# A change to a kernel

A Trainium2 kernel in raw Bass. Each change is traced through the code before it is run; then its result is given, and at the end why.

## The inputs

The reference program's inputs, by name, type and shape:

~~~text
x: float32 [64, 64, 256]
cond_512: float32 [64, 128]
itok_BxS_0_999: int32 [64, 64]
itok_BxS_0_4: int32 [64, 64]
cond_64: float32 [64, 64]
fside_Bx32_0: float32 [64, 32]
mask_BxS_ik0: int32 [64, 64]
L0_cond_down_project: float32 [256, 64]
L0_cond_down_gamma: float32 [128, 64]
L0_cond_down_beta: float32 [128, 64]
L0_cond_up_project: float32 [64, 256]
L0_cond_up_gamma: float32 [128, 256]
L0_cond_up_beta: float32 [128, 256]
L1_cond_W_dec: float32 [128, 7710]
L1_cond_b_dec: float32 [7710]
L1_cond_V: float32 [30, 256]
L2_cond_k_aff_w: float32 [256, 128]
L2_cond_k_aff_b: float32 [256]
L2_cond_k_w: float32 [256, 256]
L2_cond_k_b: float32 [256]
L2_cond_o_aff_w: float32 [256, 128]
L2_cond_o_aff_b: float32 [256]
L2_cond_o_w: float32 [256, 256]
L2_cond_o_b: float32 [256]
L3_cond_pw_g: float32 [250, 256]
L3_cond_pw_b: float32 [250, 256]
L3_cond_cp_g: float32 [5, 256]
L3_cond_cp_b: float32 [5, 256]
L3_cond_tm_g: float32 [5, 256]
L3_cond_tm_b: float32 [5, 256]
L3_cond_ms_g: float32 [3, 256]
L3_cond_ms_b: float32 [3, 256]
L3_cond_mem_W1: float32 [128, 256]
L3_cond_mem_b1: float32 [256]
L3_cond_mem_W2: float32 [256, 256]
L3_cond_mem_b2: float32 [256]
L3_cond_mem_g: float32 [256]
L3_cond_mem_be: float32 [256]
L3_cond_noi_W1: float32 [64, 256]
L3_cond_noi_b1: float32 [256]
L3_cond_noi_W2: float32 [256, 256]
L3_cond_noi_b2: float32 [256]
L3_cond_noi_g: float32 [256]
L3_cond_noi_be: float32 [256]
L3_cond_res_W1: float32 [32, 256]
L3_cond_res_b1: float32 [256]
L3_cond_res_W2: float32 [256, 256]
L3_cond_res_b2: float32 [256]
L3_cond_res_g: float32 [256]
L3_cond_res_be: float32 [256]
L3_cond_int_W1: float32 [1536, 256]
L3_cond_int_b1: float32 [256]
L3_cond_int_W2: float32 [256, 256]
L3_cond_int_b2: float32 [256]
L3_cond_int_g: float32 [256]
L3_cond_int_be: float32 [256]
L3_cond_aw: float32 [6]
~~~

## The kernel

This version passes the check below. Parts that the changes do not touch are left out, as marked.

~~~python
from contextlib import ExitStack
import concourse.bass as bass
from concourse import mybir
F32 = mybir.dt.float32
BF16 = mybir.dt.bfloat16
I32 = mybir.dt.int32
ALU = mybir.AluOpType
ACT = mybir.ActivationFunctionType
AX = mybir.AxisListType
B, S, D = 64, 64, 256
CB = 8
N = CB * S
NC = B // CB
NT = N // 128
NH, HD = 16, 16
H0 = 64
K1 = 30
# ... lines 18 to 20 left out
SH = S // 2
MLPS = ("mem", "noi", "res")
def build(nc, t, out):
    ctx = ExitStack()
    with ctx:
        def sb(name, shape, dt=F32):
            return ctx.enter_context(nc.sbuf_tensor(name, shape, dt))
        def sem(name):
            return ctx.enter_context(nc.semaphore(name))
# ... lines 30 to 40 left out
        u_last = sb("u_last", [K1, B])
        v1 = sb("v1", [K1, D])
        kwT = sb("kwT", [128, 2, D])
# ... lines 44 to 51 left out
        last_gb = sb("last_gb", [128, 2, D])
# ... lines 53 to 55 left out
        bd = sb("bd", [128, 2, SH, 128])
        w_dec = bd[:, :, :, :].rearrange("p h s c -> p (h s c)")[:, 0:K1 * (D + 1)].rearrange("p (k i) -> p k i", k=K1)
        ownrow = sb("ownrow", [128, CB])
# ... lines 59 to 64 left out
        x0 = sb("x0", [128, 2, N])
        u_chunk = sb("u_chunk", [128, 2, CB, 32])
        u1 = sb("u1", [K1, N])
        ys = sb("ys", [128, 2, N])
# ... lines 69 to 75 stand in the diff
        zs = sb("zs", [128, 2, 32])
        rz = sb("rz", [128, 2, 32])
        et = sb("et", [128, 2, 16, 48])
        osb = sb("osb", [128, 2, 512])
        gtm = sb("gtm", [128, 2, N])
        av = sb("av", [128, NH, S])
        attnT = sb("attnT", [128, 2, N])
        tT = sb("tT", [128, 2, N])
        tmp_o, th = tT, tT
        x1r = sb("x1r", [128, 2, N])
        x2T = sb("x2T", [128, 2, N])
        x2k = sb("x2k", [128, NT, D])
# ... lines 88 to 91 left out
        xn = sb("xn", [128, NT, D])
        h1 = sb("h1", [128, NT, D])
        pwgb = sb("pwgb", [128, NT, 2 * D])
        xnT = sb("xnT", [128, 2, N])
# ... lines 96 to 100 left out
        yn = h1
# ... lines 102 to 139 left out
        pp = ctx.enter_context(nc.psum_tensor("pp", [128, 4 * 512], F32))
        ph = ctx.enter_context(nc.psum_tensor("ph", [128, 1024], F32))
        pk = ctx.enter_context(nc.psum_tensor("pk", [128, 1024], F32))
        P01, P23 = pp[:, 0:1024], pp[:, 1024:2048]
        P0, P1, P2 = pp[:, 0:512], pp[:, 512:1024], pp[:, 1024:1536]
        kv_dram = nc.dram_tensor("kv_dram", [HD, NH, CB, S], F32, kind="Internal").ap()
        av_dram = nc.dram_tensor("av_dram", [CB, NH, HD, S], F32, kind="Internal").ap()
        u_dram = nc.dram_tensor("u_dram", [128, 2, B * 32], F32, kind="Internal").ap()
        x1_dram = nc.dram_tensor("x1_dram", [128, NC, 2 * N], F32, kind="Internal").ap()
        s_cond = sem("conditioning_loaded"); s_load = sem("layers_loaded"); s_late = sem("late_loads"); s_wdec = [sem("w_dec_half0"), sem("w_dec_half1")]
        s_const = sem("constants_set"); s_tab = sem("tables_moved")
        s_settled = sem("settled")
        ps_par = sem("ps_params"); ps_u = sem("ps_u_parts"); ps_mh = sem("ps_mlp_hidden")
        ps_ss = sem("ps_demod_sums"); ps_h2 = sem("ps_mlp_out"); ps_vT = sem("ps_mlp_out_T"); ps_vec = sem("ps_vec")
        ps_tb = sem("ps_table_shifts")
        vs_par = sem("vs_params"); vs_sq = sem("vs_squares"); vs_ss = sem("vs_demod_sums"); vs_aw = sem("vs_aw")
        vs_w1 = sem("vs_w1_scaled"); vs_mlp = sem("vs_mlp_hidden"); vs_u = sem("vs_u"); d_usave = sem("u_saved")
        d_u = sem("u_chunk_loaded"); vs_mv = sem("vs_mlp_variance")
        vs_vec = sem("vs_mlp_out"); vs_vT = sem("vs_mlp_out_T"); vs_row = sem("vs_vec_rows")
        vs_parts = sem("vs_parts"); vs_seq = sem("vs_seq"); vs_last = sem("vs_setup_done")
        vs_last_u = sem("vs_u_last")
        as_aw = sem("as_aw_exp"); as_mx = sem("as_mlp_pre"); as_mth = sem("as_mlp_tanh")
        gs_dem = sem("gs_demod"); gs_rs = sem("gs_mlp_rstd"); g_pw = sem("g_pw_now")
        d_x = sem("x_loaded"); d_x1w = sem("x1_stored"); d_x1r = sem("x1_back")
        d_kvw = sem("kx_stored"); d_kt = sem("keys_loaded"); d_vt = sem("values_loaded"); d_ow = sem("av_stored"); d_or = sem("attnT_loaded")
        d_idx = sem("indices_loaded"); d_pw = [sem(f"pw_gathered{i}") for i in range(NT)]; d_out = sem("out_stored")
        p_xT = sem("p_xT"); p_down = sem("p_down"); p_db = sem("p_db"); p_up = sem("p_up"); p_ub = sem("p_ub")
        p_u = sem("p_u"); p_v1 = sem("p_v1"); p_kx = sem("p_kx"); p_s = sem("p_scores")
        p_eT = sem("p_weights_T"); p_av = sem("p_av"); p_back = sem("p_av_back"); p_o = sem("p_o"); p_x2k = sem("p_x2k"); p_xnT = sem("p_xnT"); p_tg = sem("p_tm_gain")
# ... lines 169 to 175 stand in the diff
        a_xnT = sem("a_xnT"); a_hnT = sem("a_hnT"); a_th = sem("a_th")
        v_t1 = sem("v_t1"); v_row_in = sem("v_row_in"); v_t2 = sem("v_t2"); v_max = sem("v_max")
        v_row_mid = sem("v_row_mid"); v_up = sem("v_up"); v_x0a = sem("v_x0a")
        v_x0 = sem("v_x0"); v_u1 = sem("v_u1"); v_x1 = sem("v_x1"); v_ys = sem("v_ys"); v_kx = sem("v_kx")
        v_o = sem("v_o"); v_x2 = sem("v_x2"); v_bn = [sem(f"v_bn{i}") for i in range(3)]
        v_mv = [sem(f"v_mv{i}") for i in range(3)]; v_xn = sem("v_xn"); v_h1a = sem("v_h1a"); v_h1 = sem("v_h1")
        v_hn = sem("v_hn"); v_tT = sem("v_tT"); v_sT = sem("v_sT"); v_hT = sem("v_hT"); v_hid = sem("v_hid")
        v_rz = sem("v_rz"); v_yn = sem("v_yn"); v_yg = sem("v_yg")
        g_oh = sem("g_onehot"); g_ind = sem("g_ind"); g_ao = sem("g_ao")
        g_ve = [sem(f"g_ve{i}") for i in range(3)]; g_rs = [sem(f"g_rstd{i}") for i in range(3)]
        g_x2b = sem("g_x2b"); g_y = sem("g_y")
        def after(eng, s, c, n=1):
            if c < 0:
                return
            eng.wait_ge(s, (c + 1) * n)
        def settled(eng):
            eng.sem_inc(s_settled, 1)
        def per_batch(ap, rows_, c):
            return ap[:, c * CB:c * CB + CB].unsqueeze(2).to_broadcast([rows_, CB, S])
        def per_batch2(ap, c):
            return ap[:, :, c * CB:c * CB + CB].unsqueeze(3).to_broadcast([128, 2, CB, S])
        def by_batch(ap):
            return ap.rearrange("p (b s) -> p b s", s=S)
        def by_batch2(ap):
            return ap.rearrange("p a (b s) -> p a b s", s=S)
        def halves(ap):
            return ap.rearrange("p (a n) -> p a n", a=2)
        def first(c):
            return c == 0
# ... lines 205 to 215 left out
        late_loads = (
# ... lines 217 to 224 left out
            (last_gb[:, :, :], t["last_gb"].broadcast_to([128, 2, D])))
        COND, LAYERS, LATE = 16 * len(cond_loads), 16 * len(layer_loads), 16 * len(late_loads)
        @block.sync
        def _(sp):
# ... lines 229 to 232 left out
                sp.dma_start(w_dec[:, :, 128 * f:128 + f * (D - 127)],
                             t["w_dec"][:, :, 128 * f:128 + f * (D - 127)]).then_inc(s_wdec[f], 16)
            for dst, src in layer_loads:
# ... lines 236 to 242 stand in the diff
                             ).then_inc(d_usave, 16)
            sp.wait_ge(d_usave, 64)
            def small_tables():
                sp.wait_ge(vs_parts, 1)
                for s in range(3):
                    sp.dma_start(tables[5 * s:5 * s + 5, :], parts5[:, s, :] if s < 2 else parts5l
                                 ).then_inc(s_tab, 16)
                    sp.dma_start(tables[15 + 3 * s:18 + 3 * s, :], parts3[:, s, :] if s < 2 else parts3l
                                 ).then_inc(s_tab, 16)
                    sp.dma_start(b2_parts[s:s + 1, :], b2p[:, s, :]).then_inc(s_tab, 16)
            def step(n, a, v, d, e):
                if a is not None:
                    after(sp, p_u, a - 1)
                    sp.dma_start(u_chunk[:, :, :, :].rearrange("p i b k -> p i (b k)"),
                                 u_dram[:, :, a * CB * 32:(a + 1) * CB * 32]).then_inc(d_u, 16)
                if d is not None:
                    after(sp, d_x1w, d, 16)
                    after(sp, v_x2, d - 1, 2)
                    sp.dma_start(x1r[:, :, :].rearrange("p a n -> p (a n)"), x1_dram[:, d, :]).then_inc(d_x1r, 16)
# ... lines 262 to 264 left out
                if v is not None:
                    after(sp, g_oh, v - 1)
                    sp.dma_start(idx_rows[0:15, :], t["c_idx"][0:1, v * N:v * N + N].broadcast_to([15, N])
# ... lines 268 to 273 stand in the diff
                    after(sp, d_or, v - 1, 32)
                    for b in range(CB):
# ... lines 276 to 283 stand in the diff
                    for f in range(2):
# ... lines 285 to 307 stand in the diff
                    small_tables()
            sp.wait_ge(d_out, 16 * NC)
            sp.wait_ge(d_x1w, 16 * NC)
            sp.wait_ge(d_kvw, 32 * NC)
            sp.wait_ge(d_ow, 16 * CB * NC)
        @block.gpsimd
        def _(gp):
            gp.memset(neghalf[:, :], -0.5).then_inc(s_const, 1)
# ... lines 316 to 330 stand in the diff
            def rsqrt(i, c):
                after(gp, v_mv[i], c, NT)
                settled(gp)
                gp.tensor_scalar(ve[:, i, :], mv[:, i, :, 1], LN_EPS, None, ALU.add).then_inc(g_ve[i], 1)
                after(gp, g_ve[i], c)
                gp.tensor_tensor(rstd[:, i, :], ve[:, i, :], neghalf[:, 0:NT], ALU.pow).then_inc(g_rs[i], 1)
            def step(n, a, v, d, e):
                if e is not None:
                    rsqrt(2, e)
                if d is not None:
                    after(gp, d_or, d, 32)
                    gp.tensor_tensor(by_batch2(attnT[:, :, :]), by_batch2(attnT[:, :, :]),
                                     per_batch2(style[:, 1, :, :], d), ALU.mult).then_inc(g_ao, 1)
# ... lines 344 to 349 left out
                    if first(d):
                        gp.wait_ge(s_tab, 9 * 16)
                    gp.tensor_copy(by_batch(ind[:, :]), per_batch(batch_eye[0:B, :], B, d)).then_inc(g_ind, 1)
                if e is not None:
                    after(gp, v_yg, e)
                    after(gp, g_x2b, e)
                    gp.tensor_tensor(yn[:, :, :], yn[:, :, :], x2k[:, :, :], ALU.add).then_inc(g_y, 1)
                    after(gp, g_y, e)
                    gp.dma_start(out[:, e * NT:e * NT + NT, :], yn[:, :, :]).then_inc(d_out, 16)
# ... lines 359 to 392 left out
        def _(pe):
            mm, tr = pe.matmul, pe.transpose
# ... lines 395 to 435 left out
            def networks_out():
                pe.wait_ge(vs_mlp, 1)
                pe.wait_ge(vs_u, 8)
                for m, name in enumerate(MLPS):
                    for k in range(2):
                        ins = mm(ph[0:B, 256 * m:256 * m + 256], mx[:, m, k, :], mw2[name][:, k, :],
                                 start=(k == 0), stop=(k == 1))
                ins.then_inc(ps_h2, 1)
# ... lines 444 to 464 left out
            def proj(dst, w, x, s):
                for o in range(2):
                    for k in range(2):
                        ins = mm(dst[:, 512 * o:512 * o + 512], w[:, k, 128 * o:128 * o + 128], x[:, k, :],
                                 start=(k == 0), stop=(k == 1))
                ins.then_inc(s, 1)
            def scores(h, v):
                pe.wait_ge(a_bk, 16 * v + 8 * h + 8)
                after(pe, a_av, v - 1, 2)
                for i in range(4):
                    for pair in range(2):
                        for r in range(4):
# ... lines 477 to 483 stand in the diff
                pe.wait_ge(v_p, 2 * v + h + 1)
                for i in range(4):
                    o = 512 * h + 128 * i
                    ins = tr(pk[:, o:o + 128], es[:, h, 128 * i:128 * i + 128], ident[:, :])
                ins.then_inc(p_eT, 1)
            def values(h, v):
                pe.wait_ge(a_et, 2 * v + h + 1)
                pe.wait_ge(a_bv, 16 * v + 8 * h + 8)
                for i in range(4):
                    for pair in range(2):
                        for r in range(4):
                            s = 8 * i + 2 * r + pair
                            o = 512 * h + 128 * i
                            ins = mm(pk[32 * r:32 * r + 32, o:o + 128],
                                     et[:, h, 4 * i + r, 16 * pair:16 * pair + 32], bd[:, h, s, :],
                                     start=(i == 0 and pair == 0), stop=(i == 3 and pair == 1), skip_group_check=True)
                ins.then_inc(p_av, 1)
            def values_back(h, v):
                pe.wait_ge(a_osb, 2 * v + h + 1)
                for i in range(4):
                    o = 512 * h + 128 * i
                    ins = tr(pk[:, o:o + 128], osb[:, h, 128 * i:128 * i + 128], ident[:, :])
                ins.then_inc(p_back, 1)
            def down_shift(a):
                after(pe, v_row_in, a)
                settled(pe)
                mm(P1[0:H0, :], db_rows[64:128, :], row_in, start=True, stop=True).then_inc(p_db, 1)
# ... lines 511 to 515 left out
            def hidden(k0, x, s, start=False, stop=False):
                for o in range(2):
                    for k in range(2):
                        ins = mm(ph[:, 512 * o:512 * o + 512], w1[:, k0 + k, 128 * o:128 * o + 128], x[:, k, :],
                                 start=start and k == 0, stop=stop and k == 1, skip_group_check=True)
                ins.then_inc(s, 1)
# ... lines 522 to 527 left out
            def step(n, a, v, d, e):
                last = min(n, NC - 1)
                if a is not None:
# ... lines 531 to 535 left out
                    turn(P23, xin, p_xT)
                if first(a):
                    first_factor(0)
# ... lines 539 to 554 stand in the diff
                        ins = mm(P0, w_down[:, k, :], xT[:, k, :], start=(k == 0), stop=(k == 1))
# ... lines 556 to 563 stand in the diff
                        o = ph[:, D * j:D * j + D]
                        for k in range(2):
                            mm(o, hid[:, k, 128 * j:128 * j + 128], w2[:, k, :], start=(k == 0), stop=False)
                        ins = mm(o, ones3[:, :], b2_parts[:, :], start=False, stop=True)
                        if j == 0 and a is not None:
                            down_shift(a)
# ... lines 570 to 575 stand in the diff
                        mm(P23[:, 512 * o:512 * o + 512], w_up[:, 128 * o:128 * o + 128], act0,
                           start=True, stop=True)
                    mm(P0[64:128, :], w_up[:, D:D + H0], act0, start=True, stop=True).then_inc(p_up, 1)
# ... lines 579 to 585 stand in the diff
                    for o in range(2):
                        ins = mm(P01[:, 512 * o:512 * o + 512], ub_rows[64:128, 128 * o:128 * o + 128], row_mid,
                                 start=True, stop=True)
                    ins.then_inc(p_ub, 1)
                if first(a):
# ... lines 591 to 598 stand in the diff
                    if first(d):
# ... lines 600 to 606 stand in the diff
                    after(pe, v_kx, last if a is None else a - 1)
                    after(pe, a_hnT, d - 1)
                    for j in range(NT):
                        for f in range(2):
                            q = D * j + 128 * f
# ... lines 612 to 637 stand in the diff
                        ins = mm(P01[:, 512 * o:512 * o + 512], v1[:, 128 * o:128 * o + 128], u1[:, :],
                                 start=True, stop=True)
# ... lines 640 to 645 stand in the diff
                        q = 3 * D + 128 * o
                        mm(ph[:, 512 * o:512 * o + 512], tables[:, q:q + 128], onehot[:, :], start=False, stop=False,
                           skip_group_check=True)
                    after(pe, g_ind, d)
                    for o in range(2):
                        mm(ph[:, 512 * o:512 * o + 512], vec_rows[:, 128 * o:128 * o + 128], ind[:, :],
                           start=False, stop=False, skip_group_check=True)
                    after(pe, v_xn, d, NT)
                    if a is not None:
                        after(pe, v_x1, a)
# ... lines 656 to 669 stand in the diff
                        after(pe, v_kx, a)
                    else:
                        after(pe, a_x2k, d)
                    gain(P23, 2 * D, p_sg)
                    after(pe, v_sT, d)
                    hidden(10, xnT, p_hs)
                    after(pe, v_hn, d, NT)
                    turn(P23, h1, p_hnT)
                    after(pe, a_xnT, d)
                    gain(P01, 0, p_cg)
# ... lines 680 to 682 left out
        def _(act):
            fn = act.activation
            def networks():
                act.wait_ge(vs_aw, 2)
                fn(awx[:, 0:6], aw, ACT.Exp).then_inc(as_aw, 1)
                act.wait_ge(ps_mh, 1)
                for m in range(3):
                    for a in range(2):
                        q = 64 * (2 * m + a)
                        fn(mx[:, m, a, :], pk[:, q:q + 64], ACT.Identity, bias=cols[:, 8 + 2 * m + a:9 + 2 * m + a]
# ... lines 693 to 719 stand in the diff
                fn(es[:, h, :], es[:, h, :], ACT.Exp, scale=SCALE).then_inc(a_ex, 1)
            def weights_out(h, v):
                act.wait_ge(p_eT, 2 * v + h + 1)
# ... lines 723 to 729 stand in the diff
            def outputs(h, v):
                act.wait_ge(p_av, 2 * v + h + 1)
                if v > 0:
                    act.wait_ge(p_back, 2 * v - 1 + h)
                fn(osb[:, h, :], pk[:, 512 * h:512 * h + 512], ACT.Copy).then_inc(a_osb, 1)
            def outputs_back(h, v):
                act.wait_ge(p_back, 2 * v + h + 1)
                if h == 0:
                    after(act, d_ow, v - 1, 16 * CB)
                fn(av[:, :, SH * h:SH * h + SH], pk[:, 512 * h:512 * h + 512].rearrange("p (s j) -> p j s", j=NH),
                   ACT.Copy).then_inc(a_av, 1)
            def step(n, a, v, d, e):
# ... lines 742 to 792 stand in the diff
        @block.vector
        def _(ve_):
            tt, ts, stt, cp = ve_.tensor_tensor, ve_.tensor_scalar, ve_.scalar_tensor_tensor, ve_.tensor_copy
# ... lines 796 to 802 left out
            cp(dg[:, :], ph[0:H0, 0:64])
# ... lines 804 to 809 left out
            cp(ub_rows[64:128, :], ph[64:128, 576:832]).then_inc(vs_par, 1)
            ve_.wait_ge(vs_par, 1)
            tt(style2, style[:, :, :, :], style[:, :, :, :], ALU.mult).then_inc(vs_sq, 1)
            ve_.wait_ge(s_load, LAYERS)
            def own_rows():
                ve_.reduce_sum(ownrow[:, :], ident[:, :].rearrange("p (b x) -> p b x", b=CB), AX.X).then_inc(v_own, 1)
            def first_factor(i):
# ... lines 817 to 819 left out
                for j in range(2):
                    tt(u_piece[2 * (i // 2) + j][:, :, k0:k1], src[:, 32 * j:32 * j + 32, :],
                       bdec[:, i // 2, k0:k1].unsqueeze(1).to_broadcast([128, 32, k1 - k0]), ALU.add
                       ).then_inc(vs_u, 1)
            def last_feature():
                ts(u_last[:, :], ph[0:K1, 896:960], bdec_last, None, ALU.add).then_inc(vs_last_u, 1)
# ... lines 826 to 882 left out
            def moments(i, src, c):
                for j in range(NT):
                    ve_.bn_stats(stats[:, i, j, :], src[:, j, :]).then_inc(v_bn[i], 1)
                after(ve_, v_bn[i], c, NT)
                settled(ve_)
                for j in range(NT):
                    ve_.bn_aggr(mv[:, i, j, :], stats[:, i, j, :]).then_inc(v_mv[i], 1)
            def normalise(i, dst, src, c, s):
                after(ve_, v_mv[i], c, NT)
                after(ve_, g_rs[i], c)
                for j in range(NT):
                    ts(dst[:, j, :], src[:, j, :], mv[:, i, j, 0:1], rstd[:, i, j:j + 1], ALU.subtract, ALU.mult
                       ).then_inc(s, 1)
            def shift(h, v):
                ve_.wait_ge(p_s, 2 * v + h + 1)
                if v > 0:
                    ve_.wait_ge(p_eT, 2 * v - 1 + h)
                sc = pk[:, 512 * h:512 * h + 512].rearrange("p (q j) -> p q j", j=NH)
                ve_.tensor_reduce(nm[:, h, :], sc, AX.X, ALU.max, negate=True).then_inc(v_max, 1)
                ve_.wait_ge(v_max, 2 * v + h + 1)
                tt(es[:, h, :].rearrange("p (q j) -> p q j", j=NH), sc,
                   nm[:, h, :].unsqueeze(2).to_broadcast([128, 32, NH]), ALU.add).then_inc(v_sub, 1)
            def quotients(h, v):
                ve_.wait_ge(a_ex, 2 * v + h + 1)
                w = es[:, h, :].rearrange("p (q j) -> p q j", j=NH)
                ve_.reduce_sum(zs[:, h, :], w, AX.X).then_inc(v_sum, 1)
                ve_.wait_ge(v_sum, 2 * v + h + 1)
                ve_.reciprocal(rz[:, h, :], zs[:, h, :]).then_inc(v_rz, 1)
                ve_.wait_ge(v_rz, 2 * v + h + 1)
                tt(w, w, rz[:, h, :].unsqueeze(2).to_broadcast([128, 32, NH]), ALU.mult).then_inc(v_p, 1)
            def step(n, a, v, d, e):
                if first(a):
                    first_factor(0)
                if e is not None:
                    after(ve_, a_th, e)
                    after(ve_, p_y, e - 1)
                    stt(hid[:, :, :], th[:, :, :], 1.0, halves(ph[:, :]), ALU.add, ALU.mult).then_inc(v_hid, 1)
                if a is not None:
                    after(ve_, p_down, a)
                    after(ve_, a_act0, a - 1)
                    tt(by_batch(row_in), by_batch(P0[64:128, :]),
                       per_batch(batch_eye[64:128, :], 64, a), ALU.mult).then_inc(v_row_in, 1)
                    tt(by_batch(t1), by_batch(P0[0:H0, :]), per_batch(dg[:, :], H0, a), ALU.mult
# ... lines 926 to 957 stand in the diff
                    squares()
                    first_factor(2)
                if a is not None:
# ... lines 961 to 970 stand in the diff
                        ve_.wait_ge(s_tab, 9 * 16)
                    tt(by_batch2(tmp_o[:, :, :]), by_batch2(halves(ph[:, :])), per_batch2(demod[:, 1, :, :], d),
                       ALU.mult).then_inc(v_o, 1)
                    after(ve_, v_o, d)
                    after(ve_, d_x1r, d, 16)
# ... lines 976 to 985 stand in the diff
                    demod_sums()
# ... lines 987 to 994 stand in the diff
                    tt(x1[:, :, :], x0[:, :, :], halves(P01), ALU.add).then_inc(v_x1, 1)
                    after(ve_, v_x1, a)
                    tt(by_batch2(ys[:, :, :]), by_batch2(x1[:, :, :]), per_batch2(style[:, 0, :, :], a), ALU.mult
                       ).then_inc(v_ys, 1)
# ... lines 999 to 1014 stand in the diff
                    after(ve_, gs_dem, a)
                    if first(a):
                        ve_.wait_ge(d_usave, 64)
                    tt(by_batch2(kx[:, :, :]), by_batch2(halves(P23)), per_batch2(demod[:, 0, :, :], a), ALU.mult
                       ).then_inc(v_kx, 1)
                if first(a):
# ... lines 1021 to 1032 stand in the diff
            for n in STEPS:
                step(n, *roles(n))
def kernel(**inputs):
# ... lines 1036 to 1042 left out
    kperm = lambda a: a.reshape(NH, HD, -1).transpose(1, 0, 2).reshape(D, -1)
# ... lines 1044 to 1082 left out
~~~

## The check

Each version is built for the chip and then run in the instruction-level simulator with its race detector on. The run must end, and the outputs must be finite and agree with the reference within bounds. A version can fail by a data race, a semaphore race, a deadlock, NaN or inf, wrong values, a read of memory that it has not written, or a refusal by the build. The simulator fills memory that was never written with NaN and refuses most reads of bytes that still belong to an earlier tile.

## Change 1, to the kernel above

~~~diff
--- before.py
+++ after.py
@@ -69,7 +69,9 @@
         x1 = sb("x1", [128, 2, N])
         kx = sb("kx", [128, 2, N])
         kxb = sb("kxb", [128, 2, N])
-        kt = sb("kt", [128, 48, S])
+        kt = sb("kt", [128, NH, S])
+        kc = sb("kc", [128, S // 2, 48])
+        vc = sb("vc", [128, S, HD])
         vt = sb("vt", [128, HD, S])
         nm = sb("nm", [128, 2, 32])
         es = sb("es", [128, 2, 512])
@@ -169,7 +171,7 @@
         p_sg = sem("p_ms_gain"); p_cg = sem("p_cp_gain"); p_hnT = sem("p_hnT"); p_hx = sem("p_hid_x")
         p_ht = sem("p_hid_t"); p_hs = sem("p_hid_s"); p_hid = sem("p_hid"); p_y = sem("p_y")
         a_xT = sem("a_xT"); a_act0 = sem("a_act0"); a_ex = sem("a_ex"); a_kxb = sem("a_kxb")
-        a_bk = sem("a_key_blocks"); a_bv = sem("a_value_blocks"); a_et = sem("a_weights_T"); a_osb = sem("a_osb")
+        a_kc = sem("a_keys_turned"); a_vc = sem("a_values_turned"); a_bk = sem("a_key_blocks"); a_bv = sem("a_value_blocks"); a_et = sem("a_weights_T"); a_osb = sem("a_osb")
         a_av = sem("a_av"); a_gtm = sem("a_gtm")
         v_own = sem("v_own_rows"); v_sub = sem("v_shifted"); v_sum = sem("v_sums"); v_p = sem("v_weights")
         a_x2k = sem("a_x2k")
@@ -236,7 +238,7 @@
                 sp.dma_start(dst, src).then_inc(s_load, 16)
             for dst, src in late_loads:
                 sp.dma_start(dst, src).then_inc(s_late, 16)
-            sp.wait_ge(s_const, 14)
+            sp.wait_ge(s_const, 13)
             for i in range(4):
                 sp.wait_ge(vs_u, 4 * (i // 2) + 4)
                 sp.dma_start(u_dram[:, i // 2, 1024 * (i % 2):1024 * (i % 2) + 1024], u_pieces[i]
@@ -268,6 +270,19 @@
                                  ).then_inc(d_idx, 16)
                     sp.dma_start(idx_rows[15:24, :], t["m_idx"][0:1, v * N:v * N + N].broadcast_to([9, N])
                                  ).then_inc(d_idx, 16)
+                if a is not None:
+                    after(sp, v_x1, a)
+                    sp.dma_start(x1_dram[:, a, :], x1[:, :, :].rearrange("p a n -> p (a n)")).then_inc(d_x1w, 16)
+                    after(sp, a_kxb, a, 2)
+                    after(sp, d_vt, a - 1, 16 * CB)
+                    after(sp, d_kt, a - 1, 16 * CB)
+                    for f in range(2):
+                        sp.dma_start(kv_dram[8 * f:8 * f + 8].rearrange("d h b s -> (d h) (b s)"), kxb[:, f, :]
+                                     ).then_inc(d_kvw, 16)
+                    after(sp, d_kvw, a, 32)
+                    after(sp, a_kc, a - 1, 2)
+                    for b in range(CB):
+                        sp.dma_start(kt[16 * b:16 * b + 16, :, :], kv_dram[:, :, b, :]).then_inc(d_kt, 16)
                 if v is not None:
                     after(sp, a_av, v, 2)
                     settled(sp)
@@ -276,8 +291,10 @@
                         sp.dma_start(av_dram[b].rearrange("h d s -> d h s"), av[16 * b:16 * b + 16, :, :]
                                      ).then_inc(d_ow, 16)
                 if a is not None:
-                    after(sp, v_x1, a)
-                    sp.dma_start(x1_dram[:, a, :], x1[:, :, :].rearrange("p a n -> p (a n)")).then_inc(d_x1w, 16)
+                    after(sp, a_vc, a - 1, 2)
+                    for b in range(CB):
+                        sp.dma_start(vt[16 * b:16 * b + 16, :, :], kv_dram[:, :, b, :].rearrange("d h s -> h d s")
+                                     ).then_inc(d_vt, 16)
                 if v is not None:
                     after(sp, d_ow, v, 16 * CB)
                     after(sp, p_o, v - 1)
@@ -285,23 +302,6 @@
                         sp.dma_start(attnT[:, f, :].rearrange("p (b s) -> p b s", s=S),
                                      av_dram[:, 8 * f:8 * f + 8, :, :].rearrange("b h d s -> (h d) b s")
                                      ).then_inc(d_or, 16)
-                if a is not None:
-                    after(sp, a_kxb, a, 2)
-                    after(sp, d_vt, a - 1, 16 * CB)
-                    after(sp, d_kt, a - 1, 16 * CB)
-                    for f in range(2):
-                        sp.dma_start(kv_dram[8 * f:8 * f + 8].rearrange("d h b s -> (d h) (b s)"), kxb[:, f, :]
-                                     ).then_inc(d_kvw, 16)
-                    if first(a):
-                        sp.wait_ge(s_const, 14)
-                    after(sp, d_kvw, a, 32)
-                    after(sp, p_s, a - 1, 2)
-                    for b in range(CB):
-                        sp.dma_start(kt[16 * b:16 * b + 16, NH:2 * NH, :], kv_dram[:, :, b, :]).then_inc(d_kt, 16)
-                    after(sp, a_bv, a - 1, 16)
-                    for b in range(CB):
-                        sp.dma_start(vt[16 * b:16 * b + 16, :, :], kv_dram[:, :, b, :].rearrange("d h s -> h d s")
-                                     ).then_inc(d_vt, 16)
             for n in STEPS:
                 step(n, *roles(n))
                 if n == 1:
@@ -316,15 +316,14 @@
             gp.memset(w_down[:, :, H0:128], 1.0).then_inc(s_const, 1)
             gp.memset(w_up[:, D:D + H0], 1.0).then_inc(s_const, 1)
             gp.memset(ones3[:, :], 1.0).then_inc(s_const, 1)
-            gp.memset(kt[:, 0:NH, :], 0.0).then_inc(s_const, 1)
-            gp.memset(kt[:, 2 * NH:48, :], 0.0).then_inc(s_const, 1)
+            gp.memset(kc[:, :, 16:32], 0.0).then_inc(s_const, 1)
             for h in range(2):
                 gp.memset(et[:, h, :, 16:32], 0.0).then_inc(s_const, 1)
             gp.memset(src5[:, 2 * D:3 * D], 0.0).then_inc(s_const, 1)
             gp.memset(src3[:, 0:2 * D], 0.0).then_inc(s_const, 1)
             for i in range(4):
                 gp.memset(u_piece[i][:, :, K1:32], 0.0).then_inc(s_const, 1)
-            gp.wait_ge(s_const, 14)
+            gp.wait_ge(s_const, 13)
             def networks():
                 gp.wait_ge(vs_mv, 1)
                 gp.tensor_tensor(rstd[0:B, 0, 0:3], ve[0:B, 0, 0:3], neghalf[0:B, 0:3], ALU.pow).then_inc(gs_rs, 1)
@@ -477,7 +476,7 @@
                             s = 8 * i + 2 * r + pair
                             o = 512 * h + 128 * i
                             ins = mm(pk[32 * r:32 * r + 32, o:o + 128],
-                                     kt[:, NH - NH * pair:3 * NH - NH * pair, SH * h + s], bd[:, h, s, :],
+                                     kc[:, (SH * h + s) // 2, 16 * pair:16 * pair + 32], bd[:, h, s, :],
                                      start=(i == 0 and pair == 0), stop=(i == 3 and pair == 1), skip_group_check=True)
                 ins.then_inc(p_s, 1)
             def weights_turn(h, v):
@@ -539,16 +538,10 @@
                 if e is not None:
                     after(pe, v_hT, e)
                     hidden(0, hnT, p_hid, stop=True)
-                if v is not None:
-                    if first(v):
-                        pe.wait_ge(s_const, 14)
-                    if d is not None:
-                        after(pe, a_gtm, d - 1)
-                    scores(0, v)
                 if a is not None:
                     if first(a):
                         pe.wait_ge(s_load, LAYERS)
-                        pe.wait_ge(s_const, 14)
+                        pe.wait_ge(s_const, 13)
                     after(pe, a_xT, a)
                     after(pe, v_hT, a - 3)
                     for k in range(2):
@@ -556,8 +549,6 @@
                     ins.then_inc(p_down, 1)
                 if first(a):
                     first_factor(1)
-                if v is not None:
-                    scores(1, v)
                 if e is not None:
                     after(pe, v_hid, e)
                     for j in range(NT):
@@ -570,6 +561,12 @@
                     ins.then_inc(p_y, 1)
                 elif a is not None:
                     down_shift(a)
+                if v is not None:
+                    if first(v):
+                        pe.wait_ge(s_const, 13)
+                    if d is not None:
+                        after(pe, a_gtm, d - 1)
+                    scores(0, v)
                 if a is not None:
                     after(pe, a_act0, a)
                     for o in range(2):
@@ -579,7 +576,7 @@
                 if first(a):
                     first_factor(2)
                 if v is not None:
-                    weights_turn(0, v)
+                    scores(1, v)
                 if a is not None:
                     after(pe, v_row_mid, a)
                     after(pe, v_t2, a)
@@ -591,8 +588,6 @@
                     first_factor(3)
                     demod_sums()
                     networks_hidden()
-                if v is not None:
-                    weights_turn(1, v)
                 if d is not None:
                     after(pe, g_ao, d)
                     after(pe, v_yn, d - 1, NT)
@@ -600,7 +595,15 @@
                         pe.wait_ge(vs_row, 1)
                     proj(ph, owT, attnT, p_o)
                 if v is not None:
-                    values(0, v)
+                    weights_turn(0, v)
+                if a is not None:
+                    after(pe, v_x0, a)
+                    after(pe, d_u, a, 16)
+                    for q in range(CB):
+                        for k in range(2):
+                            ins = mm(P0[0:32, S * q:S * q + S], u_chunk[:, k, q, :], x0[:, k, S * q:S * q + S],
+                                     start=(k == 0), stop=(k == 1))
+                    ins.then_inc(p_u, 1)
                 if d is not None:
                     after(pe, v_x2, d, 2)
                     after(pe, v_up, last)
@@ -612,26 +615,7 @@
                             ins = tr(P23[:, q:q + 128], x2T[:, f, 128 * j:128 * j + 128], ident[:, :])
                     ins.then_inc(p_x2k, 1)
                 if v is not None:
-                    values(1, v)
-                    values_back(0, v)
-                if a is not None:
-                    after(pe, v_x0, a)
-                    after(pe, d_u, a, 16)
-                    if d is not None:
-                        after(pe, a_x2k, d)
-                    for q in range(CB):
-                        for k in range(2):
-                            ins = mm(P2[0:32, S * q:S * q + S], u_chunk[:, k, q, :], x0[:, k, S * q:S * q + S],
-                                     start=(k == 0), stop=(k == 1))
-                    ins.then_inc(p_u, 1)
-                if v is not None:
-                    values_back(1, v)
-                if d is not None:
-                    if first(d):
-                        pe.wait_ge(s_tab, 9 * 16)
-                        pe.wait_ge(vs_last, 1)
-                    after(pe, v_o, d)
-                    hidden(4, x2T, p_hx, start=True)
+                    weights_turn(1, v)
                 if a is not None:
                     after(pe, v_u1, a)
                     for o in range(2):
@@ -640,6 +624,21 @@
                     ins.then_inc(p_v1, 1)
                     if first(v):
                         small_tables()
+                if d is not None:
+                    if first(d):
+                        pe.wait_ge(s_tab, 9 * 16)
+                        pe.wait_ge(vs_last, 1)
+                    after(pe, v_o, d)
+                    hidden(4, x2T, p_hx, start=True)
+                if v is not None:
+                    values(0, v)
+                if a is not None:
+                    after(pe, v_ys, a)
+                    if d is not None:
+                        after(pe, a_x2k, d)
+                    proj(P23, kwT, ys, p_kx)
+                    if first(a):
+                        networks_out()
                 if d is not None:
                     after(pe, g_oh, d)
                     for o in range(2):
@@ -656,14 +655,13 @@
                     else:
                         after(pe, v_hT, d - 1)
                     turn(P01, xn, p_xnT)
+                if v is not None:
+                    values(1, v)
+                    values_back(0, v)
+                    values_back(1, v)
+                if d is not None:
                     after(pe, a_av, min(d + 1, NC - 1), 2)
                     gain(pk, D, p_tg)
-                if a is not None:
-                    after(pe, v_ys, a)
-                    proj(P23, kwT, ys, p_kx)
-                    if first(a):
-                        networks_out()
-                if d is not None:
                     after(pe, v_tT, d)
                     hidden(2, tT, p_ht)
                     if a is not None:
@@ -693,27 +691,37 @@
                            ).then_inc(as_mx, 1)
                 act.wait_ge(as_mx, 6)
                 fn(mth, mx, ACT.Tanh, scale=0.5).then_inc(as_mth, 1)
+            def keys(v):
+                after(act, d_kt, v, 16 * CB)
+                after(act, p_s, v - 1, 2)
+                if first(v):
+                    act.wait_ge(s_const, 13)
+                for h in range(2):
+                    fn(kc[:, 16 * h:16 * h + 16, :].rearrange("p q (z x) -> p q z x", z=3)[:, :, 0:3:2, :],
+                       kt[:, :, SH * h:SH * h + SH].rearrange("p x (q z) -> p q z x", z=2), ACT.Copy).then_inc(a_kc, 1)
             def key_blocks(h, v, b0, b1):
                 if b0 == 0:
-                    if h == 0:
-                        after(act, d_kt, v, 16 * CB)
-                        if first(v):
-                            act.wait_ge(v_own, 1)
-                            act.wait_ge(vs_u, 8)
+                    act.wait_ge(a_kc, 2 * v + h + 1)
+                    if first(v):
+                        act.wait_ge(v_own, 1)
+                        act.wait_ge(vs_u, 8)
                     if v > 0:
                         act.wait_ge(p_av, 2 * v - 1 + h)
                 for b in range(b0, b1):
-                    fn(bd[:, h, :, 16 * b:16 * b + 16],
-                       kt[:, NH:2 * NH, SH * h:SH * h + SH].rearrange("p x s -> p s x"), ACT.Copy,
+                    fn(bd[:, h, :, 16 * b:16 * b + 16].rearrange("p (q z) x -> p q z x", z=2),
+                       kc[:, 16 * h:16 * h + 16, :].rearrange("p q (z x) -> p q z x", z=3)[:, :, 0:3:2, :], ACT.Copy,
                        scale=ownrow[:, b:b + 1]).then_inc(a_bk, 1)
+            def values_turned(v):
+                after(act, d_vt, v, 16 * CB)
+                for h in range(2):
+                    fn(vc[:, SH * h:SH * h + SH, :], vt[:, :, SH * h:SH * h + SH].rearrange("p x s -> p s x"), ACT.Copy
+                       ).then_inc(a_vc, 1)
             def value_blocks(h, v, b0, b1):
                 if b0 == 0:
-                    if h == 0:
-                        after(act, d_vt, v, 16 * CB)
+                    act.wait_ge(a_vc, 2 * v + h + 1)
                     act.wait_ge(p_s, 2 * v + h + 1)
                 for b in range(b0, b1):
-                    fn(bd[:, h, :, 16 * b:16 * b + 16],
-                       vt[:, :, SH * h:SH * h + SH].rearrange("p x s -> p s x"), ACT.Copy,
+                    fn(bd[:, h, :, 16 * b:16 * b + 16], vc[:, SH * h:SH * h + SH, :], ACT.Copy,
                        scale=ownrow[:, b:b + 1]).then_inc(a_bv, 1)
             def exponentials(h, v):
                 act.wait_ge(v_sub, 2 * v + h + 1)
@@ -723,7 +731,7 @@
                 if v > 0:
                     act.wait_ge(p_av, 2 * v - 1 + h)
                 elif h == 0:
-                    act.wait_ge(s_const, 14)
+                    act.wait_ge(s_const, 13)
                 fn(et[:, h, :, :].rearrange("p q (z x) -> p q z x", z=3)[:, :, 0:3:2, :],
                    pk[:, 512 * h:512 * h + 512].rearrange("p (q z x) -> p q z x", q=16, z=2), ACT.Copy
                    ).then_inc(a_et, 1)
@@ -742,51 +750,56 @@
                 if a is not None:
                     after(act, p_xT, a)
                     fn(xT[:, :, :], halves(P23), ACT.Copy).then_inc(a_xT, 1)
+                if v is not None:
+                    key_blocks(1, v, 0, 4)
                 if e is not None:
                     after(act, p_hid, e)
                     fn(th[:, :, :], halves(ph[:, :]), ACT.Tanh, scale=0.5).then_inc(a_th, 1)
                 if v is not None:
-                    key_blocks(1, v, 0, 8)
-                    value_blocks(0, v, 0, 4)
+                    key_blocks(1, v, 4, 8)
                 if a is not None:
                     after(act, v_t2, a)
                     fn(act0, t1, ACT.Relu).then_inc(a_act0, 1)
                 if v is not None:
+                    values_turned(v)
+                    value_blocks(0, v, 0, 4)
                     exponentials(0, v)
                     value_blocks(0, v, 4, 8)
                     exponentials(1, v)
+                    value_blocks(1, v, 0, 4)
                     weights_out(0, v)
-                    value_blocks(1, v, 0, 4)
+                if first(a):
+                    networks()
+                if d is not None:
+                    after(act, p_x2k, d)
+                    after(act, g_y, d - 1)
+                    fn(x2k[:, :, :], P23.rearrange("p (j f) -> p j f", j=NT), ACT.Copy).then_inc(a_x2k, 1)
+                if v is not None:
                     weights_out(1, v)
                     value_blocks(1, v, 4, 8)
                     outputs(0, v)
-                if d is not None:
-                    after(act, p_x2k, d)
-                    after(act, g_y, d - 1)
-                    fn(x2k[:, :, :], P23.rearrange("p (j f) -> p j f", j=NT), ACT.Copy).then_inc(a_x2k, 1)
-                if first(a):
-                    networks()
-                if v is not None:
-                    outputs(1, v)
-                    outputs_back(0, v)
-                    outputs_back(1, v)
-                if d is not None:
-                    after(act, p_xnT, d)
-                    after(act, p_hs, d - 1)
-                    fn(xnT[:, :, :], halves(P01), ACT.Copy).then_inc(a_xnT, 1)
-                    after(act, p_tg, d)
-                    after(act, v_tT, d - 1)
-                    fn(gtm[:, :, :], halves(pk[:, :]), ACT.Copy).then_inc(a_gtm, 1)
                 if a is not None:
                     after(act, v_kx, a)
                     after(act, d_kvw, a - 1, 32)
                     for f in range(2):
                         fn(kxb[:, f, :], kx[:, f, :], ACT.Identity, bias=cols[:, 2 + f:3 + f]).then_inc(a_kxb, 1)
                 if d is not None:
+                    after(act, p_xnT, d)
+                    after(act, p_hs, d - 1)
+                    fn(xnT[:, :, :], halves(P01), ACT.Copy).then_inc(a_xnT, 1)
+                if v is not None:
+                    outputs(1, v)
+                    outputs_back(0, v)
+                    outputs_back(1, v)
+                if d is not None:
+                    after(act, p_tg, d)
+                    after(act, v_tT, d - 1)
+                    fn(gtm[:, :, :], halves(pk[:, :]), ACT.Copy).then_inc(a_gtm, 1)
                     after(act, p_hnT, d)
                     after(act, p_hid, d - 1)
                     fn(hnT[:, :, :], halves(P23), ACT.Copy).then_inc(a_hnT, 1)
                 if a is not None:
+                    keys(a)
                     key_blocks(0, a, 0, 8)
             for n in STEPS:
                 step(n, *roles(n))
@@ -926,32 +939,29 @@
                        ).then_inc(v_t1, 1)
                 if first(a):
                     first_factor(1)
-                if v is not None:
-                    shift(0, v)
                 if a is not None:
                     after(ve_, p_db, a)
                     after(ve_, v_t1, a)
                     tt(t1, t1, P1[0:H0, :], ALU.add).then_inc(v_t2, 1)
+                y = ph[:, :].rearrange("p (j f) -> p j f", j=NT)
                 if e is not None:
                     after(ve_, p_y, e)
-                    y = ph[:, :].rearrange("p (j f) -> p j f", j=NT)
                     moments(2, y, e)
                 if v is not None:
-                    shift(1, v)
-                    quotients(0, v)
+                    shift(0, v)
                 if a is not None:
                     after(ve_, p_up, a)
                     tt(by_batch(row_mid), by_batch(P0[64:128, :]), per_batch(batch_eye[64:128, :], B, a), ALU.mult
                        ).then_inc(v_row_mid, 1)
-                if v is not None:
-                    quotients(1, v)
-                if e is not None:
-                    normalise(2, yn, y, e, v_yn)
-                if a is not None:
                     tt(by_batch2(x0[:, :, :]), by_batch2(halves(P23)), per_batch2(ug[:, :, :], a), ALU.mult
                        ).then_inc(v_up, 1)
                     if first(v):
                         networks_norm()
+                if e is not None:
+                    normalise(2, yn, y, e, v_yn)
+                if v is not None:
+                    shift(1, v)
+                if a is not None:
                     after(ve_, v_up, a)
                     stt(x0[:, :, :], xT[:, :, :], 2.0, x0[:, :, :], ALU.mult, ALU.add).then_inc(v_x0a, 1)
                 if first(a):
@@ -961,10 +971,8 @@
                     after(ve_, p_ub, a)
                     after(ve_, v_x0a, a)
                     tt(x0[:, :, :], x0[:, :, :], halves(P01), ALU.add).then_inc(v_x0, 1)
-                if e is not None:
-                    after(ve_, v_yn, e, NT)
-                    tt(yn[:, :, :], yn[:, :, :], last_gb[:, 0:1, :].to_broadcast([128, NT, D]), ALU.mult
-                       ).then_inc(v_yg, 1)
+                if v is not None:
+                    quotients(0, v)
                 if d is not None:
                     after(ve_, p_o, d)
                     if first(d):
@@ -976,10 +984,8 @@
                     for f in range(2):
                         stt(x2T[:, f, :], tmp_o[:, f, :], cols[:, 6 + f:7 + f], x1r[:, f, :], ALU.add, ALU.add
                             ).then_inc(v_x2, 1)
-                if d is not None:
-                    after(ve_, a_x2k, d)
-                    moments(0, x2k, d)
-                    normalise(0, xn, x2k, d, v_xn)
+                if v is not None:
+                    quotients(1, v)
                 if first(a):
                     first_factor(3)
                     last_feature()
@@ -987,8 +993,11 @@
                     networks_hidden()
                 if a is not None:
                     after(ve_, p_u, a)
-                    tt(by_batch(u1[:, :]), by_batch(P2[0:K1, :]), per_batch(u_last[:, :], K1, a), ALU.add
+                    tt(by_batch(u1[:, :]), by_batch(P0[0:K1, :]), per_batch(u_last[:, :], K1, a), ALU.add
                        ).then_inc(v_u1, 1)
+                if d is not None:
+                    after(ve_, a_x2k, d)
+                    moments(0, x2k, d)
                 if a is not None:
                     after(ve_, p_v1, a)
                     after(ve_, d_x1w, a - 1, 16)
@@ -999,16 +1008,11 @@
                     if first(v):
                         small_tables()
                 if d is not None:
-                    for j in range(NT):
-                        after(ve_, d_pw[j], d, 16)
-                    after(ve_, d_out, d - 1, 16)
-                    after(ve_, v_xn, d, NT)
-                    tt(h1[:, :, :], xn[:, :, :], pwgb[:, :, 0:D], ALU.mult).then_inc(v_h1a, 1)
-                    after(ve_, a_xnT, d)
-                    after(ve_, a_gtm, d)
-                    tt(tT[:, :, :], xnT[:, :, :], gtm[:, :, :], ALU.mult).then_inc(v_tT, 1)
-                    after(ve_, v_h1a, d)
-                    tt(h1[:, :, :], h1[:, :, :], pwgb[:, :, D:2 * D], ALU.add).then_inc(v_h1, 1)
+                    normalise(0, xn, x2k, d, v_xn)
+                if e is not None:
+                    after(ve_, v_yn, e, NT)
+                    tt(yn[:, :, :], yn[:, :, :], last_gb[:, 0:1, :].to_broadcast([128, NT, D]), ALU.mult
+                       ).then_inc(v_yg, 1)
                 if a is not None:
                     after(ve_, p_kx, a)
                     after(ve_, a_kxb, a - 1, 2)
@@ -1021,12 +1025,22 @@
                     own_rows()
                     networks_moments()
                 if d is not None:
+                    for j in range(NT):
+                        after(ve_, d_pw[j], d, 16)
+                    after(ve_, d_out, d - 1, 16)
+                    after(ve_, v_xn, d, NT)
+                    tt(h1[:, :, :], xn[:, :, :], pwgb[:, :, 0:D], ALU.mult).then_inc(v_h1a, 1)
+                    after(ve_, v_h1a, d)
+                    tt(h1[:, :, :], h1[:, :, :], pwgb[:, :, D:2 * D], ALU.add).then_inc(v_h1, 1)
                     after(ve_, v_h1, d)
                     moments(1, h1, d)
+                    after(ve_, a_xnT, d)
+                    after(ve_, a_gtm, d)
+                    tt(tT[:, :, :], xnT[:, :, :], gtm[:, :, :], ALU.mult).then_inc(v_tT, 1)
+                    normalise(1, h1, h1, d, v_hn)
                     after(ve_, p_sg, d)
                     after(ve_, v_tT, d)
                     tt(xnT[:, :, :], xnT[:, :, :], halves(P23), ALU.mult).then_inc(v_sT, 1)
-                    normalise(1, h1, h1, d, v_hn)
                     after(ve_, a_hnT, d)
                     after(ve_, p_cg, d)
                     tt(hnT[:, :, :], hnT[:, :, :], halves(P01), ALU.mult).then_inc(v_hT, 1)
~~~

### Trace

1. The hunks in order.
 - Buffers: `kt` shrinks to [128,16,64]; `kc` [128,32,48] and `vc` [128,64,16] are new.
 - Semaphores: `a_kc` and `a_vc` are new; every remaining `s_const` target goes from 14 to 13.
 - SP: the x1 store, kx store and `kt` loads move ahead of the `av` store; the `vt` loads sit between the `av` store and the `attnT` loads.
 - GpSimd: two `kt` memsets become one `kc` memset.
 - PE: `scores` reads `kc`; attention calls move; `p_u` goes from `P2` to `P0[0:32]`; `p_kx` moves ahead of `p_xnT`.
 - ACT: `keys` and `values_turned` are new, the block builders read `kc`/`vc`, and `kxb`, `x2k`, `xnT` and `outputs` are reordered.
 - DVE: `shift`, `quotients`, `normalise(2)`, the `v_yg` multiply, `moments(0)`, `normalise(0)`, h1 and tT are reordered; `u1` reads `P0`.

2. Constant count. neghalf, w_down, w_up and ones3 give 4, `kc` 1, `et` 2, src5 and src3 2, `u_piece` 4: total 13. Space grows from 12288 to 4096+6144+4096 = 14336 bytes, 2 KiB per partition; no total can be formed.

3. Does `kc` hold what `scores` expects? `keys` writes `[:, :, 0:3:2, :]`, columns 0-15 (even s) and 32-47 (odd s), from `kt` as (q z); the memset fills 16-31. For h=0, i=0, r=1, pair=1, s=3: row 1, columns 16:48, zeros then key 3. For h=1, s=31: row 31, again odd. `key_blocks` puts (q, z) at s=2q+z of `bd`. The values match the old layout. The operands are ScalarE copies in SBUF, with three free dimensions.

4. Are the new buffers ordered? For `kc`, `after(act, p_s, v - 1, 2)` waits 2v, so the old scores are done. PE reads it after `a_bk`, and `key_blocks` itself waits `a_kc` 2v+h+1. The zeros are covered by `s_const` 13. For `kt`, SP waits `a_kc` 2a before reloading. For `vt`, SP waits `a_vc` 2a. For `vc`, the readers of v-1 incremented `a_bv`, `values(1)` waited on it, and ACT's `outputs(1)` waited on `p_av` before the next `values_turned`. All are closed by waits.

5. Does `p_u` in `P0` collide? PE waits `v_x0`, issued by the DVE instruction that read `P01`; `p_v1` then waits `v_u1` before overwriting `P01`. Each q group closes (k=0 start, k=1 stop) before the next start in that bank, so the Trainium skill's rule that a start clears the written-bits of the whole bank in its quadrants costs nothing. `p_kx` into `P23` waits `a_x2k` and, through `v_ys`, `v_up`. Closed.

6. SP reorder. `av` of v now waits behind `a_kxb` of a. ACT issues `kxb` before `outputs(1)` and `outputs_back`, so no loop appears there. `values_turned(v)` needs `d_vt` for v, loaded in the preceding step. `keys(a)` at the end of ACT's step needs `d_kt` for a, loaded in SP's earlier block. Closed.

7. Attention chain across engines. PE: `scores(0)`, p_up, `scores(1)`, p_ub, p_o, `weights_turn(0)`, p_u, p_x2k, `weights_turn(1)`, p_v1. DVE: `shift(0)`, row_mid, up, `normalise(2)`, `shift(1)`, x0, `quotients(0)`, x2, `quotients(1)`, u1. ACT: `exponentials(0)`, `exponentials(1)`, `weights_out(0)`, x2k. Each wait in this part refers to something earlier in the other queues: `v_p` 2v+1 precedes the `p_o` wait on DVE, and `p_eT` 2v+1 precedes p_x2k on PE.

8. DVE's tail, where the last block's output is finished. The new order is `after(ve_, a_x2k, d)`, `moments(0, x2k, d)`, x1, ys, `normalise(0, ...)`, and only then `tt(yn ...).then_inc(v_yg, 1)` for e. In the old order the `v_yg` multiply stood before the `a_x2k` wait. Who needs `v_yg`? GpSimd: `after(gp, v_yg, e)`, then the add of `x2k` that increments `g_y`. Who needs `g_y`? ACT: `after(act, g_y, d - 1)` ahead of the copy into `x2k` that increments `a_x2k`. Could that be a cycle inside one step?

9. It is one if e = d-1 in the same step. `roles` is in left-out lines, so the relation must come from printed ones. PE opens the `ph` accumulation for d with `hidden(4, x2T, p_hx, start=True)` and closes it in the e branch with `hidden(0, hnT, p_hid, stop=True)`; the next d's `proj(ph, ...)` reuses `ph` after `after(pe, v_yn, d - 1, NT)`, which this step's e branch satisfies. Likewise `min(d + 1, NC - 1)` makes v = d+1, and `v_hT` at a-3 makes e = a-3. So a, v, d, e are n, n-1, n-2, n-3.

10. Numbers. At n=2, d=0 and e is None: `g_y` for -1 returns at once, so the step runs on. At n=3, d=1 and e=0. ACT waits `g_y` >= 1 before writing `x2k`. The first `g_y` increment needs `v_yg` >= 1, which GpSimd awaits. DVE has issued no `v_yg` yet; it stands at `a_x2k` >= 2, whose second increment is the ACT copy being held. The cycle is DVE, ACT, GpSimd, DVE. These queues are in order, and no other printed line increments `v_yg`, `g_y` or `a_x2k`. A middle step (d=4, e=3) has the same cycle but is never reached.

11. The remainder of DVE. `h1` is written after `d_out` d-1, which also depends on `g_y`, but stands after `v_yg`, so it adds nothing. `tT` waits `a_gtm`, which ACT issues before `hnT`; that closes. The body of PE's `small_tables`, now earlier at n=1, is left out; no finding rests on it.

12. Weighing: the new `kc`, `vc` and `P0` accesses are all ordered by waits, and steps 0 to 2 show no fault in the printed lines. The loop at n=3 is independent of timing, since each of three engines waits on the next. The forecast is a deadlock, with ACT held on `g_y`, GpSimd on `v_yg` and DVE on `a_x2k`.

Verdict before the run: it deadlocks (chance of passing: 3 in 100).

### Result

The version deadlocked.

~~~text
DeadlockException: Deadlock detected!
simulate(): machine quiescent with 10 timeline(s) still parked — deadlock:
  Core 0: DVE waits for ACT, ACT waits for PL, PL waits for DVE.
  Core 0: DVE is stuck at I-4501 (BNStats, kernel.py:898): a_x2k (Sem193) is 1 and must be >= 2. ACT I-3647 (Activation, kernel.py:776) would add 1, but ACT is stuck at it; 6 more instructions would add to it.
  Core 0: ACT is stuck at I-3647 (Activation, kernel.py:776): g_y (Sem238) is 0 and must be >= 1. PL I-608 (TensorTensor, kernel.py:355) would add 1, but comes 1 instruction after I-607, where PL is stuck; 7 more instructions would add to it.
  Core 0: PL is stuck at I-607 (EventSemaphore, just before kernel.py:355): v_yg (Sem227) is 0 and must be >= 1. DVE I-4523 (TensorTensor, kernel.py:1014) would add 1, but comes 17 instructions after I-4501, where DVE is stuck; 7 more instructions would add to it.
  Core 0: SP is stuck at I-244 (DMACopy, kernel.py:275): v_x1 (Sem206) is 3 and must be >= 4. DVE I-4513 (TensorTensor, kernel.py:1004) would add 1, but comes 10 instructions after I-4501, where DVE is stuck; 4 more instructions would add to it.
  Core 0: PE is stuck at I-1797 (EventSemaphore, just before kernel.py:467): v_ys (Sem2
~~~

## Trying a fix

Trace steps 8 to 10 found this loop: DVE at `a_x2k` 1 of 2, ACT at `g_y` 0 of 1, PL at `v_yg` 0 of 1, the missing `v_yg` multiply being 17 instructions past the DVE wait. The repair has to issue that multiply before `after(ve_, a_x2k, d)`.

~~~diff
--- before.py
+++ after.py
@@ -996,4 +996,8 @@
                     tt(by_batch(u1[:, :]), by_batch(P0[0:K1, :]), per_batch(u_last[:, :], K1, a), ALU.add
                        ).then_inc(v_u1, 1)
+                if e is not None:
+                    after(ve_, v_yn, e, NT)
+                    tt(yn[:, :, :], yn[:, :, :], last_gb[:, 0:1, :].to_broadcast([128, NT, D]), ALU.mult
+                       ).then_inc(v_yg, 1)
                 if d is not None:
                     after(ve_, a_x2k, d)
@@ -1010,8 +1014,4 @@
                 if d is not None:
                     normalise(0, xn, x2k, d, v_xn)
-                if e is not None:
-                    after(ve_, v_yn, e, NT)
-                    tt(yn[:, :, :], yn[:, :, :], last_gb[:, 0:1, :].to_broadcast([128, NT, D]), ALU.mult
-                       ).then_inc(v_yg, 1)
                 if a is not None:
                     after(ve_, p_kx, a)
~~~

DVE then raises `v_yg` before it waits for the copy or for `g_rs[0]`, so GpSimd can raise `g_y` and ACT can fill `x2k`. The waits ahead of the multiply, `p_o`, `a_ex` and `p_u` among them, are met without this step's `g_y`. Counts and space stay the same, and `yn` is still multiplied before `h1` is rewritten. The risk is a hidden race or cycle from step 3 on, where all four roles first run together, or in left-out lines. Chance of passing: 86 in 100.

The patched version passed the check.

The pass confirms that the cycle is gone and that no later deadlock or reported race was hidden behind it; the patched version was not run on a chip. The patch cures the fault and adds no wait. It gives up only the multiply's new place behind `normalise(0, xn, x2k, d, v_xn)`. Any place on DVE after `normalise(2, yn, y, e, v_yn)` and ahead of `after(ve_, a_x2k, d)` would open the cycle by the printed waits.

## Why change 1 failed

The deciding rule comes from the code's waits and the Trainium skill: the ACT, DVE and GpSimd queues are strict FIFO, so an increment that stands behind a wait cannot help to satisfy it. Before the change the multiply stood after the `v_x0` add, ahead of `after(ve_, a_x2k, d)`, and needed nothing from that step's `x2k`. A chip would hang too; not run.

The trace in hindsight. Steps 8 to 10 decided it and hold. Step 7 lists the ACT copy into `x2k` and says that each wait there refers to something earlier; that is not so for the copy's `g_y` wait, which steps 8 to 10 then follow. Step 9 inferred the roles (a, d, e = n, n-2, n-3) from printed waits because `roles` is left out; SP's `v_x1` at 3, needing 4, agrees with a=3, and the three counts with d=1, e=0. The patched version differs from the failing one only in this move and passed, so the simulator reports nothing against the `kc`, `vc` and `P0` accesses of steps 3 to 5; it settles nothing about a chip.

To carry over. When a reordering moves an increment later on one in-order queue past a wait, follow that wait's producer through the other engines' waits, with counts for the first step in which both blocks are live, to see whether it comes back to the moved increment.
